# A change to a kernel

A Trainium2 kernel in raw Bass. Each change is traced through the code before it is run; then its result is given, and at the end why.

## The inputs

From the reference program:

~~~python
kernel_name = 'mk_dlrm_tower_d1_rec_r8_bd1ec0'
~~~

The reference program's inputs, by name, type and shape:

~~~text
dense_ctx: float32 [512, 16]
ids: int32 [512, 39]
tbl_0: float32 [125000, 16]
tbl_1: float32 [1000, 16]
tbl_2: float32 [125000, 16]
tbl_3: float32 [12500, 16]
tbl_4: float32 [12500, 16]
tbl_5: float32 [1250, 16]
tbl_6: float32 [1000, 16]
tbl_7: float32 [1000, 16]
tbl_8: float32 [12500, 16]
tbl_9: float32 [1250, 16]
tbl_10: float32 [125000, 16]
tbl_11: float32 [1250, 16]
tbl_12: float32 [125000, 16]
tbl_13: float32 [1250, 16]
tbl_14: float32 [1250, 16]
tbl_15: float32 [1000, 16]
tbl_16: float32 [125000, 16]
tbl_17: float32 [12500, 16]
tbl_18: float32 [12500, 16]
tbl_19: float32 [125000, 16]
tbl_20: float32 [1000, 16]
tbl_21: float32 [125000, 16]
tbl_22: float32 [1250, 16]
tbl_23: float32 [1250, 16]
tbl_24: float32 [1250, 16]
tbl_25: float32 [125000, 16]
tbl_26: float32 [125000, 16]
tbl_27: float32 [12500, 16]
tbl_28: float32 [1000, 16]
tbl_29: float32 [1000, 16]
tbl_30: float32 [1250, 16]
tbl_31: float32 [125000, 16]
tbl_32: float32 [1250, 16]
tbl_33: float32 [1000, 16]
tbl_34: float32 [1250, 16]
tbl_35: float32 [12500, 16]
tbl_36: float32 [1000, 16]
tbl_37: float32 [12500, 16]
tbl_38: float32 [12500, 16]
W_top1: float32 [272, 512]
b_top1: float32 [512]
W_top2: float32 [512, 256]
b_top2: float32 [256]
W_top3: float32 [256, 1]
L0_rec_w0: float32 [39, 39, 128]
L0_rec_w1: float32 [39, 64, 128]
L0_rec_w2: float32 [39, 64, 128]
L0_rec_b0: float32 [128]
L0_rec_b1: float32 [128]
L0_rec_b2: float32 [128]
~~~

## The kernel

This version passes the check below.

~~~python
from contextlib import ExitStack
import numpy as np
import concourse.bass as bass
from concourse import mybir
F32 = mybir.dt.float32
F32R = mybir.dt.float32r
I32 = mybir.dt.int32
ALU = mybir.AluOpType
ACT = mybir.ActivationFunctionType
AX_X = mybir.AxisListType.X
BATCH = 512
FIELDS = 39
DIM = 16
MAPS = 128
HALF = MAPS // 2
DENSE = 16
HID1, HID2 = 512, 256
P = 128
CHUNK_ROWS = 32
COLS = CHUNK_ROWS * DIM
CHUNKS = BATCH // CHUNK_ROWS
REP = 3
RF = REP * FIELDS
SLOTS = -(-CHUNK_ROWS // REP)
STORED_ROWS = 64
SHIFTS = (FIELDS + 1) // 2
L0_TILES = -(-SHIFTS // REP)
L0_ROWS = [min(REP, SHIFTS - REP * j) * FIELDS for j in range(L0_TILES)]
L12_TILES = -(-FIELDS // 2)
PAIRED_TILE = 4
TILE_FIELDS = [(f, f + 1) for f in range(0, FIELDS - 1, 2)]
TILE_FIELDS.insert(PAIRED_TILE, (FIELDS - 1, FIELDS - 1))
assert FIELDS + REP * (L0_TILES - 1) + REP - 1 <= STORED_ROWS and L12_TILES == len(TILE_FIELDS)
GROUP = 2
L0_GROUPS = -(-L0_TILES // GROUP)
L12_GROUPS = L12_TILES // GROUP
GROUPS = L0_GROUPS + 2 * L12_GROUPS
PROLOGUE = L0_GROUPS + L12_GROUPS
PRODUCT_SLOTS = 8
assert GROUPS % PRODUCT_SLOTS == 0
L0_AT, L2_AT, L1_AT = 0, L0_GROUPS, L0_GROUPS + L12_GROUPS
PROLOGUE_AT = GROUPS - PROLOGUE
SPLIT = ((1, 3, 4, 5, 6, 7, 8), (0, 1, 3, 4, 5, 6, 7))
PAIRED_GROUP = PAIRED_TILE // GROUP
assert PAIRED_TILE % GROUP == 0 and all(PAIRED_GROUP not in split for split in SPLIT)
SPLITS = len(SPLIT[0]) + 1
SPLIT_GROUPS = [sorted(split + (PAIRED_GROUP,)) for split in SPLIT]
SPLIT_TILES = [[t for g in split for t in range(GROUP * g, GROUP * (g + 1))] + [PAIRED_TILE] for split in SPLIT]
WHOLE_TILES = [[t for t in range(L12_TILES) if t not in tiles] for tiles in SPLIT_TILES]
N_SPLIT, N_WHOLE = len(SPLIT_TILES[0]), len(WHOLE_TILES[0])
PART_SLOTS = 5
PART_SLOT = [0, 1, 2, 3, 4, 0, 1, 2, 3, 4, 0, 1, 2, 3]
assert len(PART_SLOT) == 2 * len(SPLIT[0])
VECTOR_LOWS = ((2, 4, 6, 8), (1, 2, 4, 6))
GATHERS_AFTER = {(0, 1): 1, (0, 3): 1, (0, 5): 1, (0, 7): 1, (1, 0): 1, (1, 3): 1, (1, 5): 1, (1, 7): 4}
assert sum(GATHERS_AFTER.values()) == SLOTS
B_LAYERS, B_TOP1 = 0, 3
B_TOP2 = B_TOP1 + HID1 // P
W_TOP3 = B_TOP2 + HID2 // P
SMALL = W_TOP3 + HID2 // P
SELECT_AFTER = 3
WEIGHT_CUTS = [slice(0, len(SPLIT_TILES) // 2), slice(len(SPLIT_TILES) // 2, len(SPLIT_TILES))]
SELECT_IN_LOOP = 2
COPY_AFTER = 4
SELECT_AFTER = 3
WEIGHT_CUTS = [slice(0, N_SPLIT // 2), slice(N_SPLIT // 2, N_SPLIT)]
FEED_AFTER, DIRECT_AFTER = 1, 2
LOAD_TILES = 4
LOADS = L12_TILES // LOAD_TILES
STORE_AFTER = LOADS - 2
LOAD_DMAS = [2 + (q == PAIRED_TILE // LOAD_TILES) for q in range(LOADS)]
assert PAIRED_TILE % LOAD_TILES == 0
SHIFTED_LOADS = [(0, 4), (4, L0_TILES)]
def interaction_tower(nc, tables, ids_bases, x_select, w0_upper, w0_lower, w1, w2, small,
                      dense_t, w_top1, w_top2, out):
    ctx = ExitStack()
    with ctx:
        def sb(name, shape, dt=F32):
            return ctx.enter_context(nc.sbuf_tensor(name, shape, dt))
        def bank(name):
            return ctx.enter_context(nc.psum_tensor(name, [P, COLS], F32))
        def sem(name):
            return ctx.enter_context(nc.semaphore(name))
        x_dram = nc.dram_tensor("x_dram", (CHUNKS, STORED_ROWS, COLS), F32, kind="Internal").ap()
        ids_sb = sb("ids_sb", [RF, 2, CHUNKS * SLOTS], I32)
        rows_sb = sb("rows_sb", [RF, CHUNKS * SLOTS], I32)
        x_sel_r = sb("x_sel_r", [RF, REP, RF], F32R)
        w0_sb = sb("w0_sb", [RF, L0_TILES, MAPS])
        w1_whole = sb("w1_whole", [P, N_WHOLE, MAPS])
        w2_whole = sb("w2_whole", [P, N_WHOLE, MAPS])
        w1_hi = sb("w1_hi", [P, N_SPLIT, MAPS], F32R)
        w1_lo = sb("w1_lo", [P, N_SPLIT, MAPS], F32R)
        w2_hi = sb("w2_hi", [P, N_SPLIT, MAPS], F32R)
        w2_lo = sb("w2_lo", [P, N_SPLIT, MAPS], F32R)
        small_sb = sb("small_sb", [P, SMALL])
        wt1_sb = sb("wt1_sb", [P, 2, HID1])
        wt1d_sb = sb("wt1d_sb", [DENSE, HID1])
        wt2_sb = sb("wt2_sb", [P, HID1 // P, HID2])
        dense_sb = sb("dense_sb", [DENSE, BATCH])
        rows_now = sb("rows_now", [RF, SLOTS], I32)
        gathered = sb("gathered", [RF, SLOTS * DIM])
        gathered_hi = sb("gathered_hi", [RF, SLOTS * DIM], F32R)
        gathered_lo = sb("gathered_lo", [RF, SLOTS * DIM], F32R)
        x_rows = sb("x_rows", [STORED_ROWS, COLS])
        x_shifted = sb("x_shifted", [RF, L0_TILES, COLS])
        x_spread = sb("x_spread", [P, L12_TILES, COLS])
        products = sb("products", [P, PRODUCT_SLOTS, GROUP, COLS])
        highs = sb("highs", [P, PART_SLOTS, GROUP, COLS], F32R)
        lows = sb("lows", [P, PART_SLOTS, GROUP, COLS], F32R)
        paired = sb("paired", [P, COLS], F32R)
        direct01 = sb("direct01", [P, COLS])
        direct2 = sb("direct2", [P, COLS])
        feats = sb("feats", [P, 2, BATCH])
        y_sb = sb("y_sb", [1, BATCH])
        def room(tile, rows, inner, count):
            tiles = -(-inner * count // COLS)
            return x_spread[0:rows, tile:tile + tiles, :].rearrange("p a n -> p (a n)")[:, 0:inner * count].rearrange(
                "p (j s) -> p j s", s=inner)
        w0l_sb = room(0, RF, MAPS, L0_TILES)
        x_sel = room(2, RF, RF, REP)
        w1_split = room(LOAD_TILES, P, MAPS, N_SPLIT)
        w2_split = room(2 * LOAD_TILES, P, MAPS, N_SPLIT)
        hid1 = products[:, 0:2, :, :].rearrange("p a b n -> p (a b) n")
        hid2 = products[:, 2, :, :]
        x_bank = bank("x_bank")
        x1 = bank("x1")
        x2 = bank("x2")
        z0, z1, z2 = bank("z0"), bank("z1"), bank("z2")
        hid1_banks = [bank("hid1_bank0"), bank("hid1_bank1"), x1, x_bank]
        hid2_banks = [z0, z1]
        y_bank = z2
        ids_in = sem("ids_in")
        consts_in = sem("consts_in")
        w0_in = sem("w0_in")
        w_split_in = sem("w_split_in")
        w_whole_in = sem("w_whole_in")
        tower_in = sem("tower_in")
        pool_waits = sem("pool_waits")
        sp_waits = sem("sp_waits")
        rows_known = sem("rows_known")
        w0_ready = sem("w0_ready")
        w_hi_ready = sem("w_hi_ready")
        w_lo_ready = sem("w_lo_ready")
        x_sel_ready = sem("x_sel_ready")
        rows_copied = sem("rows_copied")
        gathers_done = sem("gathers_done")
        gathered_hi_made = sem("gathered_hi_made")
        gathered_lo_made = sem("gathered_lo_made")
        x_selected = sem("x_selected")
        x_copied = sem("x_copied")
        x_stored = sem("x_stored")
        x_shifted_in = [sem(f"x_shifted_in{k}") for k in range(len(SHIFTED_LOADS))]
        x_spread_in = [sem(f"x_spread_in{q}") for q in range(LOADS)]
        products_made = sem("products_made")
        his_made = sem("his_made")
        pool_lows = sem("pool_lows")
        vector_lows = sem("vector_lows")
        groups_used = sem("groups_used")
        z0_read = sem("z0_read")
        z1_read = sem("z1_read")
        z2_read = sem("z2_read")
        direct01_summed = sem("direct01_summed")
        direct2_summed = sem("direct2_summed")
        tower_mm = sem("tower_mm")
        tower_act = sem("tower_act")
        stored = sem("stored")
        block = ctx.enter_context(nc.Block())
        def group(c, place):
            return GROUPS * (c + 1) - PROLOGUE_AT + place
        def splits(c, layer):
            return SPLITS * (2 * c + 1 + layer)
        def part_made(c, layer, g):
            return splits(c, layer) + SPLIT_GROUPS[layer].index(g) + 1
        def low_made(c, layer, g):
            by_vector = g in VECTOR_LOWS[layer]
            mine = [(k, m) for k in range(2) for m in SPLIT_GROUPS[k] if (m in VECTOR_LOWS[k]) == by_vector]
            done = len(mine) * c + sum(k == 1 for k, _ in mine) + sum(q <= (layer, g) for q in mine)
            return (vector_lows if by_vector else pool_lows), done
        def part_slot(layer, g):
            return PART_SLOT[layer * len(SPLIT[0]) + SPLIT[layer].index(g)]
        def slot_freed(c, layer, g):
            if g == PAIRED_GROUP:
                return group(c, L2_AT + g) + 1 if layer else group(c - 1, L1_AT + g) + 1
            ranks = len(PART_SLOT)
            rank = layer * len(SPLIT[0]) + SPLIT[layer].index(g)
            before = max(r for r in range(rank - ranks, rank) if PART_SLOT[r % ranks] == PART_SLOT[rank])
            k, m = divmod(before % ranks, len(SPLIT[0]))
            return group(c if before >= 0 else c - 1, (L1_AT if k else L2_AT) + SPLIT[k][m]) + 1
        def low_part(engine, layer, g, at):
            if g == PAIRED_GROUP:
                u = products[HALF:P, (at + g) % PRODUCT_SLOTS, PAIRED_TILE % GROUP, :]
                hi = paired[HALF:P, :]
                lo = hi
            else:
                u = products[:, (at + g) % PRODUCT_SLOTS, :, :]
                hi = highs[:, part_slot(layer, g), :, :]
                lo = lows[:, part_slot(layer, g), :, :]
            return engine.tensor_tensor(lo, u, hi.bitcast(F32), ALU.subtract)
        def since(count, semaphore, eng):
            if not isinstance(count, int) or count > 0:
                eng.wait_ge(semaphore, count)
        @block.sync
        def _(sp):
            sp.dma_start(ids_sb[:, :, :], ids_bases).then_inc(ids_in, 16)
            sp.dma_start(x_sel, x_select).then_inc(consts_in, 16)
            sp.dma_start(w0_sb[:, :, :], w0_upper).then_inc(w0_in, 16)
            sp.dma_start(w0l_sb, w0_lower).then_inc(w0_in, 16)
            sp.dma_start(small_sb[:, :], small).then_inc(consts_in, 16)
            for part, w in ((w1_split, w1), (w2_split, w2)):
                sp.dma_start(part, w[:, 0:N_SPLIT, :]).then_inc(w_split_in, 16)
            for part, w in ((w1_whole, w1), (w2_whole, w2)):
                sp.dma_start(part[:, :, :], w[:, N_SPLIT:, :]).then_inc(w_whole_in, 16)
            def store_x(c):
                sp.wait_ge(x_copied, c + 1)
                sp.dma_start(x_dram[c], x_rows[:, :]).then_inc(x_stored, 16)
            def load_shifted(c, used=0):
                sp.wait_ge(x_stored, 16 * (c + 1))
                sp.sem_inc(sp_waits, 1)
                since(used, products_made, sp)
                for k, (t0, t1) in enumerate(SHIFTED_LOADS):
                    for r in range(REP):
                        tiles = len(range(r + REP * t0, min(SHIFTS, r + REP * t1), REP))
                        src = x_dram[c, r + REP * t0:r + REP * t0 + FIELDS, :]
                        sp.dma_start(
                            x_shifted[r * FIELDS:(r + 1) * FIELDS, t0:t0 + tiles, :],
                            bass.AP(tensor=src.tensor, offset=src.offset,
                                    ap=[[COLS, FIELDS], [REP * COLS, tiles], [1, COLS]])).then_inc(x_shifted_in[k], 16)
            def load_spread(c, q):
                t0, t1 = q * LOAD_TILES, (q + 1) * LOAD_TILES
                if t0 == PAIRED_TILE:
                    sp.dma_start(x_spread[:, t0, :],
                                 x_dram[c, TILE_FIELDS[t0][0], :].partition_broadcast(P)).then_inc(x_spread_in[q], 16)
                    t0 += 1
                for i in range(2):
                    f = TILE_FIELDS[t0][i]
                    sp.dma_start(x_spread[i * HALF:(i + 1) * HALF, t0:t1, :],
                                 x_dram[c, f:f + 2 * (t1 - t0) - 1:2, :].partition_broadcast(HALF)
                                 ).then_inc(x_spread_in[q], 16)
            store_x(0)
            load_shifted(0)
            sp.wait_ge(w0_ready, 1)
            sp.wait_ge(x_sel_ready, 1)
            for q in range(LOADS):
                if q > 0:
                    sp.wait_ge(w_lo_ready, 2 * min(q, 2))
                load_spread(0, q)
            store_x(1)
            load_shifted(1, L0_GROUPS)
            sp.dma_start(wt1_sb[:, :, :], w_top1[0:2 * P, :].rearrange("(a p) m -> p a m", p=P)).then_inc(tower_in, 16)
            sp.dma_start(wt1d_sb[:, :], w_top1[2 * P:2 * P + DENSE, :]).then_inc(tower_in, 16)
            sp.dma_start(wt2_sb[:, :, :], w_top2.rearrange("(a p) m -> p a m", p=P)).then_inc(tower_in, 16)
            sp.dma_start(dense_sb[:, :], dense_t).then_inc(tower_in, 16)
            def turn(c, more):
                for q in range(LOADS):
                    sp.wait_ge(products_made, group(c, L2_AT + (q + 1) * LOAD_TILES // GROUP))
                    load_spread(c + 1, q)
                    if more and q == STORE_AFTER:
                        store_x(c + 2)
                if more:
                    load_shifted(c + 2, group(c, L2_AT))
            with sp.Fori(0, CHUNKS - 2) as c:
                turn(c, True)
            turn(CHUNKS - 2, False)
            sp.wait_ge(tower_act, HID1 // P + HID2 // P + 1)
            sp.dma_start(out, y_sb[:, :]).then_inc(stored, 16)
            sp.wait_ge(stored, 16)
        @block.gpsimd
        def _(pool):
            def wait(semaphore, count):
                pool.wait_ge(semaphore, count)
                pool.sem_inc(pool_waits, 1)
            def take_rows(c):
                nc.gpsimd.tensor_copy(rows_now[:, :], rows_sb[:, bass.ds(c * SLOTS, SLOTS)]).then_inc(rows_copied, 1)
                wait(rows_copied, c + 1)
            def gather(slots):
                for i in slots:
                    nc.gpsimd.indirect_dma_start(
                        out=gathered[:, i * DIM:(i + 1) * DIM], out_offset=None, in_=tables,
                        in_offset=bass.IndirectOffsetOnAxis(ap=rows_now[:, i:i + 1], axis=0),
                    ).then_inc(gathers_done, 16)
            def gathered_low(c):
                since(c, x_selected, pool)
                pool.wait_ge(gathered_hi_made, c + 1)
                nc.gpsimd.tensor_tensor(gathered_lo[:, :], gathered[:, :], gathered_hi[:, :].bitcast(F32),
                                        ALU.subtract).then_inc(gathered_lo_made, 1)
            def low_parts(c, layer, at, select, gathers):
                for g in SPLIT_GROUPS[layer]:
                    if g not in VECTOR_LOWS[layer]:
                        pool.wait_ge(his_made, part_made(c, layer, g))
                        low_part(nc.gpsimd, layer, g, at).then_inc(pool_lows, 1)
                    if select and (layer, g) == (0, SPLIT[0][0]):
                        gathered_low(c + 2)
                        if gathers:
                            wait(gathered_lo_made, c + 3)
                            take_rows(c + 3)
                    if gathers and (layer, g) in GATHERS_AFTER:
                        before = sum(k for place, k in GATHERS_AFTER.items() if place < (layer, g))
                        gather(range(before, before + GATHERS_AFTER[layer, g]))
            def turn(c, more, gathers):
                low_parts(c, 0, L2_AT, more, gathers)
                low_parts(c, 1, L1_AT, more, gathers)
            wait(rows_known, 1)
            for c in range(2):
                if c > 0:
                    wait(gathered_lo_made, c)
                take_rows(c)
                gather(range(SLOTS))
                gathered_low(c)
            wait(gathered_lo_made, 2)
            take_rows(2)
            gather(range(SLOTS))
            low_parts(-1, 1, L1_AT, False, False)
            with pool.Fori(0, CHUNKS - 3) as c:
                turn(c, True, True)
            turn(CHUNKS - 3, True, False)
            turn(CHUNKS - 2, False, False)
            low_parts(CHUNKS - 1, 0, 0, False, False)
        @block.scalar
        def _(act):
            def copy_x(c):
                act.wait_ge(x_selected, c + 1)
                since(16 * c, x_stored, act)
                nc.scalar.activation(x_rows[:, :], x_bank[0:STORED_ROWS, :], ACT.Copy).then_inc(x_copied, 1)
            def gathered_high(c):
                act.wait_ge(gathers_done, 16 * SLOTS * (c + 1))
                since(c, x_selected, act)
                nc.scalar.activation(gathered_hi[:, :], gathered[:, :], ACT.Copy).then_inc(gathered_hi_made, 1)
            def feed(z, z_made, z_read, x_next, x_used, bias_at):
                act.wait_ge(groups_used, z_made)
                since(x_used, products_made, act)
                bias = small_sb[0:HALF, bias_at:bias_at + 1]
                nc.scalar.activation(x_next[0:HALF, :], z[0:HALF, :], ACT.Relu, bias=bias).then_inc(z_read, 1)
                nc.scalar.activation(x_next[HALF:P, :], z[0:HALF, :], ACT.Relu, bias=bias).then_inc(z_read, 1)
            def layer0_feed(c):
                prologue = isinstance(c, int) and c < 0
                feed(z0, L0_GROUPS if prologue else group(c, L2_AT), z0_read, x1, 0 if prologue else group(c, 0), 0)
            def layer0_direct(c):
                since(c + 1, direct01_summed, act)
                nc.scalar.activation(direct01[0:HALF, :], z0[HALF:P, :], ACT.Relu,
                                     bias=small_sb[HALF:P, 0:1]).then_inc(z0_read, 1)
            def layer1_out(c):
                feed(z1, group(c, 0), z1_read, x2, group(c - 1, L1_AT), 1)
                nc.scalar.activation(direct01[HALF:P, :], z1[HALF:P, :], ACT.Relu,
                                     bias=small_sb[HALF:P, 1:2]).then_inc(z1_read, 1)
            def layer2_out(c, at=L2_AT):
                act.wait_ge(groups_used, group(c, at + L12_GROUPS))
                act.wait_ge(direct2_summed, c + 1)
                nc.scalar.activation(direct2[:, :], z2[:, :], ACT.Relu, bias=small_sb[:, 2:3]).then_inc(z2_read, 1)
            def high_part(c, layer, g, at):
                act.wait_ge(products_made, group(c, at + g) + 1)
                since(slot_freed(c, layer, g), groups_used, act)
                slot = (at + g) % PRODUCT_SLOTS
                if g == PAIRED_GROUP:
                    src, dst = products[:, slot, PAIRED_TILE % GROUP, :], paired[:, :]
                else:
                    src, dst = products[:, slot, :, :], highs[:, part_slot(layer, g), :, :]
                nc.scalar.activation(dst, src, ACT.Copy).then_inc(his_made, 1)
            act.sem_inc(z2_read, 1)
            act.wait_ge(consts_in, 2 * 16)
            nc.scalar.activation(y_sb[0:1, 0:1], small_sb[0:1, 0:1], ACT.Relu)
            nc.scalar.activation(x_sel_r[:, :, :], x_sel, ACT.Copy).then_inc(x_sel_ready, 1)
            act.wait_ge(w_split_in, 2 * 16)
            for w, w_hi in ((w1_split, w1_hi), (w2_split, w2_hi)):
                for tiles in WEIGHT_CUTS:
                    nc.scalar.activation(w_hi[:, tiles, :], w[:, tiles, :], ACT.Copy).then_inc(w_hi_ready, 1)
            gathered_high(0)
            copy_x(0)
            gathered_high(1)
            layer0_feed(-1)
            layer0_direct(-1)
            for g in SPLIT_GROUPS[1]:
                high_part(-1, 1, g, L1_AT)
                if g == SELECT_AFTER:
                    copy_x(1)
            def turn(c, more):
                layer1_out(c)
                if more:
                    gathered_high(c + 2)
                for g in range(L12_GROUPS):
                    if g in SPLIT_GROUPS[0]:
                        high_part(c, 0, g, L2_AT)
                    if g == FEED_AFTER:
                        layer0_feed(c)
                    if g == DIRECT_AFTER:
                        layer0_direct(c)
                    if more and g == COPY_AFTER:
                        copy_x(c + 2)
                for g in SPLIT_GROUPS[1]:
                    high_part(c, 1, g, L1_AT)
                layer2_out(c)
            with act.Fori(0, CHUNKS - 2) as c:
                turn(c, True)
            turn(CHUNKS - 2, False)
            layer1_out(CHUNKS - 1)
            for g in SPLIT_GROUPS[0]:
                high_part(CHUNKS - 1, 0, g, 0)
            layer2_out(CHUNKS - 1, 0)
            act.wait_ge(tower_in, 4 * 16)
            for m in range(HID1 // P):
                act.wait_ge(tower_mm, m + 1)
                nc.scalar.activation(hid1[:, m, :], hid1_banks[m][:, :], ACT.Relu,
                                     bias=small_sb[:, B_TOP1 + m:B_TOP1 + m + 1]).then_inc(tower_act, 1)
            for m in range(HID2 // P):
                act.wait_ge(tower_mm, HID1 // P + m + 1)
                nc.scalar.activation(hid2[:, m, :], hid2_banks[m][:, :], ACT.Relu,
                                     bias=small_sb[:, B_TOP2 + m:B_TOP2 + m + 1]).then_inc(tower_act, 1)
            act.wait_ge(tower_mm, HID1 // P + HID2 // P + 1)
            nc.scalar.activation(y_sb[:, :], y_bank[0:1, :], ACT.Copy).then_inc(tower_act, 1)
        @block.vector
        def _(dve):
            dve.sem_inc(direct2_summed, 1)
            dve.wait_ge(ids_in, 16)
            nc.vector.tensor_tensor(rows_sb[:, :], ids_sb[:, 0, :], ids_sb[:, 1, :], ALU.add).then_inc(rows_known, 1)
            dve.wait_ge(w0_in, 2 * 16)
            nc.vector.tensor_tensor(w0_sb[:, :, :], w0_sb[:, :, :], w0l_sb, ALU.add).then_inc(w0_ready, 1)
            for k, (w, w_hi, w_lo) in enumerate(((w1_split, w1_hi, w1_lo), (w2_split, w2_hi, w2_lo))):
                for i, tiles in enumerate(WEIGHT_CUTS):
                    dve.wait_ge(w_hi_ready, len(WEIGHT_CUTS) * k + i + 1)
                    nc.vector.tensor_tensor(w_lo[:, tiles, :], w[:, tiles, :],
                                            w_hi[:, tiles, :].bitcast(F32), ALU.subtract).then_inc(w_lo_ready, 1)
            def multiply(c, place, groups, tiles, spread, x):
                since(group(c, place) - PRODUCT_SLOTS + groups, groups_used, dve)
                n = spread.shape[0]
                slot = place % PRODUCT_SLOTS
                made = products[0:n, slot:slot + groups, :, :].rearrange("p g t n -> p (g t) n")[:, 0:tiles, :]
                nc.vector.tensor_tensor(made, spread, x[0:n, :].unsqueeze(1).to_broadcast([n, tiles, COLS]),
                                        ALU.mult).then_inc(products_made, groups)
            def layer0_products(c, at=L0_AT):
                dve.wait_ge(x_selected, c + 2)
                for k, (first, end) in enumerate(SHIFTED_LOADS):
                    dve.wait_ge(x_shifted_in[k], 16 * REP * (c + 2))
                    t0 = first
                    while t0 < end:
                        t1 = t0
                        while t1 < end and L0_ROWS[t1] == L0_ROWS[t0]:
                            t1 += 1
                        multiply(c, at + t0 // GROUP, -(-(t1 - t0) // GROUP), t1 - t0,
                                 x_shifted[0:L0_ROWS[t0], t0:t1, :], x_bank)
                        t0 = t1
            later = []
            def low_parts():
                for c, layer, g, at in later:
                    dve.wait_ge(his_made, part_made(c, layer, g))
                    low_part(nc.vector, layer, g, at).then_inc(vector_lows, 1)
                later.clear()
            def layer_products(c, layer, at, x, loaded, sums):
                for q in range(LOADS):
                    if loaded is not None:
                        dve.wait_ge(x_spread_in[q], LOAD_DMAS[q] * 16 * loaded)
                    g = q * LOAD_TILES // GROUP
                    multiply(c, at + g, LOAD_TILES // GROUP, LOAD_TILES,
                             x_spread[:, q * LOAD_TILES:(q + 1) * LOAD_TILES, :], x)
                    low_parts()
                    later.extend((c, layer, m, at) for m in range(g, g + LOAD_TILES // GROUP)
                                 if m in VECTOR_LOWS[layer])
                    if q in sums:
                        sums[q]()
            def layer1_products(c, sums):
                dve.wait_ge(z0_read, 3 * (c + 1) + 2)
                layer_products(c, 1, L1_AT, x1, c + 2, sums)
            def layer2_products(c, sums, at=L2_AT):
                dve.wait_ge(z1_read, 3 * c + 2)
                layer_products(c, 0, at, x2, None, sums)
            def sum_direct(direct, half, c, summed):
                nc.vector.tensor_reduce(
                    feats[:, half, bass.ds(c * CHUNK_ROWS, CHUNK_ROWS)],
                    direct[:, :].rearrange("p (b d) -> p b d", d=DIM), AX_X, ALU.add).then_inc(summed, 1)
            def sum01(c):
                dve.wait_ge(z1_read, 3 * c + 3)
                dve.wait_ge(z0_read, 3 * c + 3)
                sum_direct(direct01, 0, c, direct01_summed)
            def sum2(c):
                dve.wait_ge(z2_read, c + 2)
                sum_direct(direct2, 1, c, direct2_summed)
            layer0_products(-1, PROLOGUE_AT)
            layer1_products(-1, {})
            with dve.Fori(0, CHUNKS - 1) as c:
                layer0_products(c)
                layer2_products(c, {1: lambda: sum01(c)})
                layer1_products(c, {LOADS - 1: lambda: sum2(c)})
            assert not later
            layer2_products(CHUNKS - 1, {1: lambda: sum01(CHUNKS - 1)}, 0)
            low_parts()
            sum2(CHUNKS - 1)
        @block.tensor
        def _(pe):
            def select_x(c, made=None):
                pe.wait_ge(gathered_lo_made, c + 1)
                since(c, x_copied, pe)
                if made is not None:
                    pe.wait_ge(products_made, made)
                cols = x_bank[0:RF, :].rearrange("p (b d) -> p b d", d=DIM)
                for r in range(REP):
                    k = len(range(r, CHUNK_ROWS, REP))
                    for part in (gathered_hi, gathered_lo):
                        last = nc.tensor.matmul(
                            cols[:, r:r + REP * (k - 1) + 1:REP, :], x_sel_r[:, r, :],
                            part[:, 0:k * DIM].rearrange("p (i d) -> p i d", d=DIM),
                            start=(part is gathered_hi), stop=(part is gathered_lo))
                last.then_inc(x_selected, 1)
            def layer0(c, at=L0_AT):
                for g in range(L0_GROUPS):
                    pe.wait_ge(products_made, group(c, at + g) + 1)
                    for t in range(g * GROUP, min((g + 1) * GROUP, L0_TILES)):
                        n = L0_ROWS[t]
                        last = nc.tensor.matmul(z0[:, :], w0_sb[0:n, t, :],
                                                products[0:n, (at + g) % PRODUCT_SLOTS, t % GROUP, :],
                                                start=(t == 0), stop=(t == L0_TILES - 1))
                    last.then_inc(groups_used, 1)
            def layer(c, layer, at, z, w_whole, w_hi, w_lo, between):
                def add(weights, moving, first=False, last=False):
                    return nc.tensor.matmul(z[:, :], weights, moving, start=first, stop=last)
                for g in range(L12_GROUPS):
                    slot = (at + g) % PRODUCT_SLOTS
                    if g in SPLIT[layer]:
                        pe.wait_ge(*low_made(c, layer, g))
                    else:
                        pe.wait_ge(products_made, group(c, at + g) + 1)
                    for t in reversed(range(g * GROUP, (g + 1) * GROUP)):
                        ends = dict(first=(t == GROUP - 1), last=(t == L12_TILES - GROUP))
                        if t == PAIRED_TILE:
                            pe.wait_ge(*low_made(c, layer, g))
                            k = SPLIT_TILES[layer].index(t)
                            add(w_lo[0:HALF, k, :], paired[0:HALF, :])
                            last = add(w_hi[:, k, :], paired[:, :])
                        elif g in SPLIT[layer]:
                            k = SPLIT_TILES[layer].index(t)
                            hi = highs[:, part_slot(layer, g), t % GROUP, :]
                            lo = lows[:, part_slot(layer, g), t % GROUP, :]
                            add(w_hi[:, k, :], hi, first=ends["first"])
                            add(w_lo[:, k, :], hi)
                            last = add(w_hi[:, k, :], lo, last=ends["last"])
                        else:
                            last = add(w_whole[:, WHOLE_TILES[layer].index(t), :],
                                       products[:, slot, t % GROUP, :], **ends)
                    last.then_inc(groups_used, 1)
                    if g in between:
                        between[g]()
            def layer1(c, between={}):
                layer(c, 1, L1_AT, z1, w1_whole, w1_hi, w1_lo, between)
            def layer2(c, at=L2_AT, between={}):
                layer(c, 0, at, z2, w2_whole, w2_hi, w2_lo, between)
            pe.wait_ge(x_sel_ready, 1)
            select_x(0)
            pe.wait_ge(w0_ready, 1)
            layer0(-1, PROLOGUE_AT)
            pe.wait_ge(w_whole_in, 2 * 16)
            pe.wait_ge(w_lo_ready, 2 * len(WEIGHT_CUTS))
            layer1(-1, {SELECT_AFTER: lambda: select_x(1, L0_GROUPS)})
            def turn(c, more):
                pe.wait_ge(z0_read, 3 * (c + 1))
                layer0(c)
                pe.wait_ge(z2_read, c + 1)
                layer2(c, between={SELECT_IN_LOOP: lambda: select_x(c + 2, group(c, L2_AT))} if more else {})
                pe.wait_ge(z1_read, 3 * (c + 1))
                layer1(c)
            with pe.Fori(0, CHUNKS - 2) as c:
                turn(c, True)
            turn(CHUNKS - 2, False)
            pe.wait_ge(tower_in, 4 * 16)
            for m in range(2):
                nc.tensor.matmul(hid1_banks[m][:, :], wt1d_sb[:, m * P:(m + 1) * P], dense_sb[:, :],
                                 start=True, stop=False)
            pe.wait_ge(z2_read, CHUNKS)
            layer2(CHUNKS - 1, 0)
            pe.wait_ge(direct01_summed, CHUNKS)
            pe.wait_ge(z0_read, 3 * CHUNKS)
            pe.wait_ge(z1_read, 3 * CHUNKS)
            for m in range(HID1 // P):
                cols = slice(m * P, (m + 1) * P)
                if m >= 2:
                    nc.tensor.matmul(hid1_banks[m][:, :], wt1d_sb[:, cols], dense_sb[:, :], start=True, stop=False)
                nc.tensor.matmul(hid1_banks[m][:, :], wt1_sb[:, 0, cols], feats[:, 0, :], start=False, stop=False)
            pe.wait_ge(z2_read, CHUNKS + 1)
            pe.wait_ge(direct2_summed, CHUNKS + 1)
            for m in range(HID1 // P):
                cols = slice(m * P, (m + 1) * P)
                nc.tensor.matmul(hid1_banks[m][:, :], wt1_sb[:, 1, cols], feats[:, 1, :],
                                 start=False, stop=True).then_inc(tower_mm, 1)
            for a in range(HID1 // P):
                pe.wait_ge(tower_act, a + 1)
                for m in range(HID2 // P):
                    mm = nc.tensor.matmul(hid2_banks[m][:, :], wt2_sb[:, a, m * P:(m + 1) * P],
                                          hid1[:, a, :], start=(a == 0), stop=(a == HID1 // P - 1))
                    if a == HID1 // P - 1:
                        mm.then_inc(tower_mm, 1)
            for m in range(HID2 // P):
                pe.wait_ge(tower_act, HID1 // P + m + 1)
                mm = nc.tensor.matmul(y_bank[0:1, :], small_sb[:, W_TOP3 + m:W_TOP3 + m + 1], hid2[:, m, :],
                                      start=(m == 0), stop=(m == HID2 // P - 1))
            mm.then_inc(tower_mm, 1)
def kernel(**inputs):
    import concourse.bacc as bacc
    from concourse.bass_utils import run_bass_kernel_spmd
    def arr(name):
        return np.ascontiguousarray(inputs[name])
    tables = [arr(f"tbl_{f}") for f in range(FIELDS)]
    starts = np.cumsum([0] + [t.shape[0] for t in tables[:-1]]).astype(np.int32)
    ids = arr("ids").astype(np.int32)
    padded = np.zeros((CHUNKS, SLOTS * REP, FIELDS), np.int32)
    padded[:, :CHUNK_ROWS] = ids.reshape(CHUNKS, CHUNK_ROWS, FIELDS)
    ids_laid = padded.reshape(CHUNKS, SLOTS, REP, FIELDS).transpose(2, 3, 0, 1).reshape(RF, CHUNKS * SLOTS)
    bases = np.tile(starts, REP)[:, None] + np.zeros((RF, CHUNKS * SLOTS), np.int32)
    f = np.arange(FIELDS)
    x_select = np.zeros((RF, REP, RF), np.float32)
    for r in range(REP):
        for q in range(REP):
            x_select[r * FIELDS + f, r, q * FIELDS + f] = 1
    w0 = arr("L0_rec_w0")
    upper = np.zeros((L0_TILES * REP, FIELDS, MAPS), np.float32)
    lower = np.zeros_like(upper)
    for s in range(SHIFTS):
        upper[s] = w0[f, (f + s) % FIELDS]
        if s:
            lower[s] = w0[(f + s) % FIELDS, f]
    def tiled(w):
        return np.ascontiguousarray(w.reshape(L0_TILES, RF, MAPS).transpose(1, 0, 2))
    def split_first(w, layer):
        halves = w.reshape(FIELDS, HALF, MAPS)[np.array(TILE_FIELDS)]
        order = SPLIT_TILES[layer] + WHOLE_TILES[layer]
        return np.ascontiguousarray(halves.reshape(L12_TILES, P, MAPS)[order].transpose(1, 0, 2))
    def column(name, parts):
        return np.ascontiguousarray(arr(name).reshape(parts, P).T)
    feeds = {
        "tables": np.concatenate(tables, axis=0),
        "ids_bases": np.ascontiguousarray(np.stack([ids_laid, bases], axis=1)),
        "x_select": x_select,
        "w0_upper": tiled(upper),
        "w0_lower": tiled(lower),
        "w1": split_first(arr("L0_rec_w1"), 1),
        "w2": split_first(arr("L0_rec_w2"), 0),
        "small": np.ascontiguousarray(np.concatenate([
            column("L0_rec_b0", 1), column("L0_rec_b1", 1), column("L0_rec_b2", 1),
            column("b_top1", HID1 // P), column("b_top2", HID2 // P), column("W_top3", HID2 // P)], axis=1)),
        "dense_t": np.ascontiguousarray(arr("dense_ctx").T),
        "w_top1": arr("W_top1"),
        "w_top2": arr("W_top2"),
    }
    nc = bacc.Bacc("TRN2", target_bir_lowering=False, num_devices=1)
    args = [nc.dram_tensor(f"in_{k}", a.shape, mybir.dt.from_np(a.dtype), kind="ExternalInput").ap()
            for k, a in feeds.items()]
    args.append(nc.dram_tensor("out_y", (1, BATCH), F32, kind="ExternalOutput").ap())
    interaction_tower(nc, *args)
    r = run_bass_kernel_spmd(nc, [{f"in_{k}": a for k, a in feeds.items()}], core_ids=[0])
    return r.results[0]["out_y"].reshape(BATCH, 1)
~~~

## The check

Each version is built for the chip and then run in the instruction-level simulator with its race detector on. The run must end, and the outputs must be finite and agree with the reference within bounds. A version can fail by a data race, a semaphore race, a deadlock, NaN or inf, wrong values, a read of memory that it has not written, or a refusal by the build. The simulator fills memory that was never written with NaN and refuses most reads of bytes that still belong to an earlier tile.

## Change 1, to the kernel above

~~~diff
--- before.py
+++ after.py
@@ -40,30 +40,33 @@
 assert GROUPS % PRODUCT_SLOTS == 0
 L0_AT, L2_AT, L1_AT = 0, L0_GROUPS, L0_GROUPS + L12_GROUPS
 PROLOGUE_AT = GROUPS - PROLOGUE
-SPLIT = ((1, 3, 4, 5, 6, 7, 8), (0, 1, 3, 4, 5, 6, 7))
+SPLIT = {0: (0, 1, 2), 2: (1, 3, 5, 7, 9), 1: (1, 3, 5, 7)}
 PAIRED_GROUP = PAIRED_TILE // GROUP
-assert PAIRED_TILE % GROUP == 0 and all(PAIRED_GROUP not in split for split in SPLIT)
-SPLITS = len(SPLIT[0]) + 1
-SPLIT_GROUPS = [sorted(split + (PAIRED_GROUP,)) for split in SPLIT]
-SPLIT_TILES = [[t for g in split for t in range(GROUP * g, GROUP * (g + 1))] + [PAIRED_TILE] for split in SPLIT]
-WHOLE_TILES = [[t for t in range(L12_TILES) if t not in tiles] for tiles in SPLIT_TILES]
-N_SPLIT, N_WHOLE = len(SPLIT_TILES[0]), len(WHOLE_TILES[0])
-PART_SLOTS = 5
-PART_SLOT = [0, 1, 2, 3, 4, 0, 1, 2, 3, 4, 0, 1, 2, 3]
-assert len(PART_SLOT) == 2 * len(SPLIT[0])
-VECTOR_LOWS = ((2, 4, 6, 8), (1, 2, 4, 6))
-GATHERS_AFTER = {(0, 1): 1, (0, 3): 1, (0, 5): 1, (0, 7): 1, (1, 0): 1, (1, 3): 1, (1, 5): 1, (1, 7): 4}
+assert PAIRED_TILE % GROUP == 0 and PAIRED_GROUP not in SPLIT[2] + SPLIT[1]
+TURN_ORDER = (0, 2, 1)
+TURN_SPLITS = [(layer, g) for layer in TURN_ORDER
+               for g in sorted(SPLIT[layer] + (() if layer == 0 else (PAIRED_GROUP,)))]
+TURN_PAIRED = [(2, PAIRED_GROUP), (1, PAIRED_GROUP)]
+TURN_GROUPS = [s for s in TURN_SPLITS if s not in TURN_PAIRED]
+SPLIT_GROUPS = {layer: [g for k, g in TURN_SPLITS if k == layer] for layer in TURN_ORDER}
+PLACE = {0: L0_AT, 2: L2_AT, 1: L1_AT}
+PART_SLOTS = 4
+assert len(TURN_GROUPS) % PART_SLOTS == 0
+SPLIT_TILES = {layer: [t for g in SPLIT[layer] for t in range(GROUP * g, GROUP * (g + 1))] + [PAIRED_TILE]
+               for layer in (1, 2)}
+WHOLE_TILES = {layer: [t for t in range(L12_TILES) if t not in SPLIT_TILES[layer]] for layer in (1, 2)}
+L0_SPLIT_TILES = GROUP * len(SPLIT[0])
+assert SPLIT[0] == tuple(range(len(SPLIT[0]))) and all(n == RF for n in L0_ROWS[:L0_SPLIT_TILES])
+VECTOR_LOWS = [(0, 0), (0, 1), (0, 2), (2, PAIRED_GROUP), (1, PAIRED_GROUP)]
+GATHERS_AFTER = {(2, 1): 1, (2, 3): 1, (2, 5): 1, (2, 7): 1, (2, 9): 1, (1, 1): 1, (1, 3): 1, (1, 7): 4}
 assert sum(GATHERS_AFTER.values()) == SLOTS
 B_LAYERS, B_TOP1 = 0, 3
 B_TOP2 = B_TOP1 + HID1 // P
 W_TOP3 = B_TOP2 + HID2 // P
 SMALL = W_TOP3 + HID2 // P
-SELECT_AFTER = 3
-WEIGHT_CUTS = [slice(0, len(SPLIT_TILES) // 2), slice(len(SPLIT_TILES) // 2, len(SPLIT_TILES))]
 SELECT_IN_LOOP = 2
 COPY_AFTER = 4
 SELECT_AFTER = 3
-WEIGHT_CUTS = [slice(0, N_SPLIT // 2), slice(N_SPLIT // 2, N_SPLIT)]
 FEED_AFTER, DIRECT_AFTER = 1, 2
 LOAD_TILES = 4
 LOADS = L12_TILES // LOAD_TILES
@@ -86,12 +89,14 @@
         rows_sb = sb("rows_sb", [RF, CHUNKS * SLOTS], I32)
         x_sel_r = sb("x_sel_r", [RF, REP, RF], F32R)
         w0_sb = sb("w0_sb", [RF, L0_TILES, MAPS])
-        w1_whole = sb("w1_whole", [P, N_WHOLE, MAPS])
-        w2_whole = sb("w2_whole", [P, N_WHOLE, MAPS])
-        w1_hi = sb("w1_hi", [P, N_SPLIT, MAPS], F32R)
-        w1_lo = sb("w1_lo", [P, N_SPLIT, MAPS], F32R)
-        w2_hi = sb("w2_hi", [P, N_SPLIT, MAPS], F32R)
-        w2_lo = sb("w2_lo", [P, N_SPLIT, MAPS], F32R)
+        w0_hi = sb("w0_hi", [RF, L0_SPLIT_TILES, MAPS], F32R)
+        w0_lo = sb("w0_lo", [RF, L0_SPLIT_TILES, MAPS], F32R)
+        w1_whole = sb("w1_whole", [P, len(WHOLE_TILES[1]), MAPS])
+        w2_whole = sb("w2_whole", [P, len(WHOLE_TILES[2]), MAPS])
+        w1_hi = sb("w1_hi", [P, len(SPLIT_TILES[1]), MAPS], F32R)
+        w1_lo = sb("w1_lo", [P, len(SPLIT_TILES[1]), MAPS], F32R)
+        w2_hi = sb("w2_hi", [P, len(SPLIT_TILES[2]), MAPS], F32R)
+        w2_lo = sb("w2_lo", [P, len(SPLIT_TILES[2]), MAPS], F32R)
         small_sb = sb("small_sb", [P, SMALL])
         wt1_sb = sb("wt1_sb", [P, 2, HID1])
         wt1d_sb = sb("wt1d_sb", [DENSE, HID1])
@@ -118,8 +123,8 @@
                 "p (j s) -> p j s", s=inner)
         w0l_sb = room(0, RF, MAPS, L0_TILES)
         x_sel = room(2, RF, RF, REP)
-        w1_split = room(LOAD_TILES, P, MAPS, N_SPLIT)
-        w2_split = room(2 * LOAD_TILES, P, MAPS, N_SPLIT)
+        w1_split = room(LOAD_TILES, P, MAPS, len(SPLIT_TILES[1]))
+        w2_split = room(2 * LOAD_TILES, P, MAPS, len(SPLIT_TILES[2]))
         hid1 = products[:, 0:2, :, :].rearrange("p a b n -> p (a b) n")
         hid2 = products[:, 2, :, :]
         x_bank = bank("x_bank")
@@ -139,6 +144,8 @@
         sp_waits = sem("sp_waits")
         rows_known = sem("rows_known")
         w0_ready = sem("w0_ready")
+        w0_hi_ready = sem("w0_hi_ready")
+        w0_lo_ready = sem("w0_lo_ready")
         w_hi_ready = sem("w_hi_ready")
         w_lo_ready = sem("w_lo_ready")
         x_sel_ready = sem("x_sel_ready")
@@ -167,34 +174,32 @@
         block = ctx.enter_context(nc.Block())
         def group(c, place):
             return GROUPS * (c + 1) - PROLOGUE_AT + place
-        def splits(c, layer):
-            return SPLITS * (2 * c + 1 + layer)
+        def halves(w):
+            return slice(0, w.shape[1] // 2), slice(w.shape[1] // 2, w.shape[1])
         def part_made(c, layer, g):
-            return splits(c, layer) + SPLIT_GROUPS[layer].index(g) + 1
+            return len(TURN_SPLITS) * c + len(SPLIT_GROUPS[1]) + TURN_SPLITS.index((layer, g)) + 1
         def low_made(c, layer, g):
-            by_vector = g in VECTOR_LOWS[layer]
-            mine = [(k, m) for k in range(2) for m in SPLIT_GROUPS[k] if (m in VECTOR_LOWS[k]) == by_vector]
-            done = len(mine) * c + sum(k == 1 for k, _ in mine) + sum(q <= (layer, g) for q in mine)
+            by_vector = (layer, g) in VECTOR_LOWS
+            mine = [s for s in TURN_SPLITS if (s in VECTOR_LOWS) == by_vector]
+            done = len(mine) * c + sum(k == 1 for k, _ in mine) + mine.index((layer, g)) + 1
             return (vector_lows if by_vector else pool_lows), done
         def part_slot(layer, g):
-            return PART_SLOT[layer * len(SPLIT[0]) + SPLIT[layer].index(g)]
+            return TURN_GROUPS.index((layer, g)) % PART_SLOTS
         def slot_freed(c, layer, g):
-            if g == PAIRED_GROUP:
-                return group(c, L2_AT + g) + 1 if layer else group(c - 1, L1_AT + g) + 1
-            ranks = len(PART_SLOT)
-            rank = layer * len(SPLIT[0]) + SPLIT[layer].index(g)
-            before = max(r for r in range(rank - ranks, rank) if PART_SLOT[r % ranks] == PART_SLOT[rank])
-            k, m = divmod(before % ranks, len(SPLIT[0]))
-            return group(c if before >= 0 else c - 1, (L1_AT if k else L2_AT) + SPLIT[k][m]) + 1
+            mine = TURN_PAIRED if (layer, g) in TURN_PAIRED else TURN_GROUPS
+            before = mine.index((layer, g)) - (1 if mine is TURN_PAIRED else PART_SLOTS)
+            k, m = mine[before]
+            return group(c if before >= 0 else c - 1, PLACE[k] + m) + 1
         def low_part(engine, layer, g, at):
-            if g == PAIRED_GROUP:
+            if (layer, g) in TURN_PAIRED:
                 u = products[HALF:P, (at + g) % PRODUCT_SLOTS, PAIRED_TILE % GROUP, :]
                 hi = paired[HALF:P, :]
                 lo = hi
             else:
-                u = products[:, (at + g) % PRODUCT_SLOTS, :, :]
-                hi = highs[:, part_slot(layer, g), :, :]
-                lo = lows[:, part_slot(layer, g), :, :]
+                n = RF if layer == 0 else P
+                u = products[0:n, (at + g) % PRODUCT_SLOTS, :, :]
+                hi = highs[0:n, part_slot(layer, g), :, :]
+                lo = lows[0:n, part_slot(layer, g), :, :]
             return engine.tensor_tensor(lo, u, hi.bitcast(F32), ALU.subtract)
         def since(count, semaphore, eng):
             if not isinstance(count, int) or count > 0:
@@ -207,9 +212,9 @@
             sp.dma_start(w0l_sb, w0_lower).then_inc(w0_in, 16)
             sp.dma_start(small_sb[:, :], small).then_inc(consts_in, 16)
             for part, w in ((w1_split, w1), (w2_split, w2)):
-                sp.dma_start(part, w[:, 0:N_SPLIT, :]).then_inc(w_split_in, 16)
+                sp.dma_start(part, w[:, 0:part.shape[1], :]).then_inc(w_split_in, 16)
             for part, w in ((w1_whole, w1), (w2_whole, w2)):
-                sp.dma_start(part[:, :, :], w[:, N_SPLIT:, :]).then_inc(w_whole_in, 16)
+                sp.dma_start(part[:, :, :], w[:, w.shape[1] - part.shape[1]:, :]).then_inc(w_whole_in, 16)
             def store_x(c):
                 sp.wait_ge(x_copied, c + 1)
                 sp.dma_start(x_dram[c], x_rows[:, :]).then_inc(x_stored, 16)
@@ -285,19 +290,20 @@
                                         ALU.subtract).then_inc(gathered_lo_made, 1)
             def low_parts(c, layer, at, select, gathers):
                 for g in SPLIT_GROUPS[layer]:
-                    if g not in VECTOR_LOWS[layer]:
+                    if (layer, g) not in VECTOR_LOWS:
                         pool.wait_ge(his_made, part_made(c, layer, g))
                         low_part(nc.gpsimd, layer, g, at).then_inc(pool_lows, 1)
-                    if select and (layer, g) == (0, SPLIT[0][0]):
+                    if select and (layer, g) == (2, SPLIT[2][0]):
                         gathered_low(c + 2)
                         if gathers:
                             wait(gathered_lo_made, c + 3)
                             take_rows(c + 3)
                     if gathers and (layer, g) in GATHERS_AFTER:
-                        before = sum(k for place, k in GATHERS_AFTER.items() if place < (layer, g))
+                        places = list(GATHERS_AFTER)
+                        before = sum(GATHERS_AFTER[place] for place in places[:places.index((layer, g))])
                         gather(range(before, before + GATHERS_AFTER[layer, g]))
             def turn(c, more, gathers):
-                low_parts(c, 0, L2_AT, more, gathers)
+                low_parts(c, 2, L2_AT, more, gathers)
                 low_parts(c, 1, L1_AT, more, gathers)
             wait(rows_known, 1)
             for c in range(2):
@@ -314,7 +320,7 @@
                 turn(c, True, True)
             turn(CHUNKS - 3, True, False)
             turn(CHUNKS - 2, False, False)
-            low_parts(CHUNKS - 1, 0, 0, False, False)
+            low_parts(CHUNKS - 1, 2, 0, False, False)
         @block.scalar
         def _(act):
             def copy_x(c):
@@ -350,18 +356,21 @@
                 act.wait_ge(products_made, group(c, at + g) + 1)
                 since(slot_freed(c, layer, g), groups_used, act)
                 slot = (at + g) % PRODUCT_SLOTS
-                if g == PAIRED_GROUP:
+                if (layer, g) in TURN_PAIRED:
                     src, dst = products[:, slot, PAIRED_TILE % GROUP, :], paired[:, :]
                 else:
-                    src, dst = products[:, slot, :, :], highs[:, part_slot(layer, g), :, :]
+                    n = RF if layer == 0 else P
+                    src, dst = products[0:n, slot, :, :], highs[0:n, part_slot(layer, g), :, :]
                 nc.scalar.activation(dst, src, ACT.Copy).then_inc(his_made, 1)
             act.sem_inc(z2_read, 1)
             act.wait_ge(consts_in, 2 * 16)
             nc.scalar.activation(y_sb[0:1, 0:1], small_sb[0:1, 0:1], ACT.Relu)
             nc.scalar.activation(x_sel_r[:, :, :], x_sel, ACT.Copy).then_inc(x_sel_ready, 1)
+            act.wait_ge(w0_ready, 1)
+            nc.scalar.activation(w0_hi[:, :, :], w0_sb[:, 0:L0_SPLIT_TILES, :], ACT.Copy).then_inc(w0_hi_ready, 1)
             act.wait_ge(w_split_in, 2 * 16)
             for w, w_hi in ((w1_split, w1_hi), (w2_split, w2_hi)):
-                for tiles in WEIGHT_CUTS:
+                for tiles in halves(w):
                     nc.scalar.activation(w_hi[:, tiles, :], w[:, tiles, :], ACT.Copy).then_inc(w_hi_ready, 1)
             gathered_high(0)
             copy_x(0)
@@ -373,12 +382,14 @@
                 if g == SELECT_AFTER:
                     copy_x(1)
             def turn(c, more):
+                for g in SPLIT_GROUPS[0]:
+                    high_part(c, 0, g, L0_AT)
                 layer1_out(c)
                 if more:
                     gathered_high(c + 2)
                 for g in range(L12_GROUPS):
-                    if g in SPLIT_GROUPS[0]:
-                        high_part(c, 0, g, L2_AT)
+                    if g in SPLIT_GROUPS[2]:
+                        high_part(c, 2, g, L2_AT)
                     if g == FEED_AFTER:
                         layer0_feed(c)
                     if g == DIRECT_AFTER:
@@ -392,8 +403,8 @@
                 turn(c, True)
             turn(CHUNKS - 2, False)
             layer1_out(CHUNKS - 1)
-            for g in SPLIT_GROUPS[0]:
-                high_part(CHUNKS - 1, 0, g, 0)
+            for g in SPLIT_GROUPS[2]:
+                high_part(CHUNKS - 1, 2, g, 0)
             layer2_out(CHUNKS - 1, 0)
             act.wait_ge(tower_in, 4 * 16)
             for m in range(HID1 // P):
@@ -413,9 +424,12 @@
             nc.vector.tensor_tensor(rows_sb[:, :], ids_sb[:, 0, :], ids_sb[:, 1, :], ALU.add).then_inc(rows_known, 1)
             dve.wait_ge(w0_in, 2 * 16)
             nc.vector.tensor_tensor(w0_sb[:, :, :], w0_sb[:, :, :], w0l_sb, ALU.add).then_inc(w0_ready, 1)
+            dve.wait_ge(w0_hi_ready, 1)
+            nc.vector.tensor_tensor(w0_lo[:, :, :], w0_sb[:, 0:L0_SPLIT_TILES, :],
+                                    w0_hi[:, :, :].bitcast(F32), ALU.subtract).then_inc(w0_lo_ready, 1)
             for k, (w, w_hi, w_lo) in enumerate(((w1_split, w1_hi, w1_lo), (w2_split, w2_hi, w2_lo))):
-                for i, tiles in enumerate(WEIGHT_CUTS):
-                    dve.wait_ge(w_hi_ready, len(WEIGHT_CUTS) * k + i + 1)
+                for i, tiles in enumerate(halves(w)):
+                    dve.wait_ge(w_hi_ready, 2 * k + i + 1)
                     nc.vector.tensor_tensor(w_lo[:, tiles, :], w[:, tiles, :],
                                             w_hi[:, tiles, :].bitcast(F32), ALU.subtract).then_inc(w_lo_ready, 1)
             def multiply(c, place, groups, tiles, spread, x):
@@ -452,7 +466,7 @@
                              x_spread[:, q * LOAD_TILES:(q + 1) * LOAD_TILES, :], x)
                     low_parts()
                     later.extend((c, layer, m, at) for m in range(g, g + LOAD_TILES // GROUP)
-                                 if m in VECTOR_LOWS[layer])
+                                 if (layer, m) in VECTOR_LOWS)
                     if q in sums:
                         sums[q]()
             def layer1_products(c, sums):
@@ -460,7 +474,7 @@
                 layer_products(c, 1, L1_AT, x1, c + 2, sums)
             def layer2_products(c, sums, at=L2_AT):
                 dve.wait_ge(z1_read, 3 * c + 2)
-                layer_products(c, 0, at, x2, None, sums)
+                layer_products(c, 2, at, x2, None, sums)
             def sum_direct(direct, half, c, summed):
                 nc.vector.tensor_reduce(
                     feats[:, half, bass.ds(c * CHUNK_ROWS, CHUNK_ROWS)],
@@ -476,6 +490,8 @@
             layer1_products(-1, {})
             with dve.Fori(0, CHUNKS - 1) as c:
                 layer0_products(c)
+                later.extend((c, 0, g, L0_AT) for g in SPLIT[0])
+                low_parts()
                 layer2_products(c, {1: lambda: sum01(c)})
                 layer1_products(c, {LOADS - 1: lambda: sum2(c)})
             assert not later
@@ -498,8 +514,19 @@
                             part[:, 0:k * DIM].rearrange("p (i d) -> p i d", d=DIM),
                             start=(part is gathered_hi), stop=(part is gathered_lo))
                 last.then_inc(x_selected, 1)
-            def layer0(c, at=L0_AT):
+            def layer0(c, at=L0_AT, split=True):
                 for g in range(L0_GROUPS):
+                    if split and g in SPLIT[0]:
+                        pe.wait_ge(*low_made(c, 0, g))
+                        for i in range(GROUP):
+                            t = g * GROUP + i
+                            hi = highs[0:RF, part_slot(0, g), i, :]
+                            lo = lows[0:RF, part_slot(0, g), i, :]
+                            for w, part in ((w0_hi, hi), (w0_lo, hi), (w0_hi, lo)):
+                                last = nc.tensor.matmul(z0[:, :], w[:, t, :], part,
+                                                        start=(t == 0 and w is w0_hi and part is hi), stop=False)
+                        last.then_inc(groups_used, 1)
+                        continue
                     pe.wait_ge(products_made, group(c, at + g) + 1)
                     for t in range(g * GROUP, min((g + 1) * GROUP, L0_TILES)):
                         n = L0_ROWS[t]
@@ -539,13 +566,14 @@
             def layer1(c, between={}):
                 layer(c, 1, L1_AT, z1, w1_whole, w1_hi, w1_lo, between)
             def layer2(c, at=L2_AT, between={}):
-                layer(c, 0, at, z2, w2_whole, w2_hi, w2_lo, between)
+                layer(c, 2, at, z2, w2_whole, w2_hi, w2_lo, between)
             pe.wait_ge(x_sel_ready, 1)
             select_x(0)
             pe.wait_ge(w0_ready, 1)
-            layer0(-1, PROLOGUE_AT)
+            layer0(-1, PROLOGUE_AT, False)
             pe.wait_ge(w_whole_in, 2 * 16)
-            pe.wait_ge(w_lo_ready, 2 * len(WEIGHT_CUTS))
+            pe.wait_ge(w_lo_ready, 2 * 2)
+            pe.wait_ge(w0_lo_ready, 1)
             layer1(-1, {SELECT_AFTER: lambda: select_x(1, L0_GROUPS)})
             def turn(c, more):
                 pe.wait_ge(z0_read, 3 * (c + 1))
@@ -628,7 +656,7 @@
         "w0_upper": tiled(upper),
         "w0_lower": tiled(lower),
         "w1": split_first(arr("L0_rec_w1"), 1),
-        "w2": split_first(arr("L0_rec_w2"), 0),
+        "w2": split_first(arr("L0_rec_w2"), 2),
         "small": np.ascontiguousarray(np.concatenate([
             column("L0_rec_b0", 1), column("L0_rec_b1", 1), column("L0_rec_b2", 1),
             column("b_top1", HID1 // P), column("b_top2", HID2 // P), column("W_top3", HID2 // P)], axis=1)),
~~~

### Trace

1. Hunks in order.
 - Constants: `SPLIT` becomes a dict with layer 0 at (0,1,2), layer 2 at (1,3,5,7,9) and layer 1 at (1,3,5,7). `TURN_SPLITS`, `TURN_GROUPS`, `TURN_PAIRED`, `PLACE`, `VECTOR_LOWS` and `GATHERS_AFTER` follow; `PART_SLOTS` goes 5 to 4.
 - SBUF: `w0_hi` and `w0_lo` are new; the whole and split weight buffers and the `room` views are resized.
 - Semaphores `w0_hi_ready` and `w0_lo_ready` are new.
 - Helpers: `halves`, `part_made`, `low_made`, `part_slot`, `slot_freed`, `low_part`.
 - SP: the cuts of the weight loads.
 - Pool: low parts of layers 2 and 1; new gather order.
 - ScalarE: `w0_hi`, layer 0 highs at the turn's start, a tail with layer 2 highs only.
 - VectorE: `w0_lo`, layer 0 lows.
 - TensorE: a split form of `layer0` into `z0`.
 - Host: key 2 for `w2`.

2. Constants. `L0_TILES`=7, with rows 117 six times and then 78; `L0_GROUPS`=4, `L12_GROUPS`=10, `GROUPS`=24, `PROLOGUE_AT`=10. `TURN_SPLITS` has 14 entries: (0,0),(0,1),(0,2) at 0..2; (2,1),(2,2),(2,3),(2,5),(2,7),(2,9) at 3..8; (1,1),(1,2),(1,3),(1,5),(1,7) at 9..13. `TURN_GROUPS` has 12, divisible by 4. The gathers sum to 7+4=11=`SLOTS`, and every key is a group that the Pool loop visits. The asserts hold.

3. Space. Per partition, the weights went from 35,840 bytes to 10,240+20,480+6,144=36,864, which adds 1,024. `highs` and `lows` lose one 4,096-byte slot each. The total shrinks. PSUM banks are unchanged.

4. Weight loads. `SPLIT_TILES[1]` has 9 tiles and `SPLIT_TILES[2]` has 11; the whole sets have 11 and 9. The slice `w[:, w.shape[1] - part.shape[1]:, :]` starts at 9 for `w1` and 11 for `w2`, as `split_first` lays them out. The views take x_spread tiles 4..6 and 8..10, inside loads 1 and 2, whose waits `w_lo_ready, 2 * min(q, 2)` cover two cuts per weight. No byte is left unwritten.

5. Who writes `w0_hi` and `w0_lo` before `layer0` reads them? ScalarE waits `w0_ready`, writes `w0_hi` and increments `w0_hi_ready`; VectorE waits for it, writes `w0_lo` and increments `w0_lo_ready`; TensorE has `pe.wait_ge(w0_lo_ready, 1)` before the first turn. VectorE's `w0_sb` sum increments `w0_ready` on completion; ScalarE waits for that before it increments `w0_hi_ready`, so VectorE's wait for `w0_hi_ready` orders its own later read too. The prologue passes `False` and uses `w0_sb` alone. The chain closes.

6. Operands of the layer 0 split. `products[0:117, ...]`, `highs[0:117, ...]` and `w0_hi` start at partition 0, the high and low parts are written as F32R, and the matmuls take 117 rows and 512 columns, one bank. `start` is true only for t=0 with `w0_hi` and `hi`; `stop` comes with t=6 in group 3, the plain form. One group in `z0` opens once, as the Trainium skill's PSUM page requires of an accumulation group's first matmul.

7. Does a slot get overwritten early? The slots are index mod 4. `slot_freed(0,0,0)`: before=-4, `mine[-4]`=(1,1), c-1=-1, `group(-1,15)+1`=6, which is the prologue's layer 1 group 1 after four layer 0 groups and group 0. For (2,3) the predecessor is (0,0) of the same turn, and for (1,7) it is (2,9). Each is consumed earlier on TensorE. The lows follow the highs through `his_made`, so they inherit this order.

8. Counts of `his_made`, prologue and turns. ScalarE makes 5 highs in the prologue: `part_made(-1,1,1)`=-14+5+9+1=1 and (1,7) gives 5. Turn 0: (0,0) gives 6, (2,1) gives 9, (1,7) gives 19; ScalarE runs layer 0, layer 2, layer 1, 3+6+5=14, in that order. Turn 7 begins at 5+98+1=104 by both counts. After turn 14 the semaphore stands at 5+14·15=215.

9. Does layer 0's low work block VectorE within a turn? `low_parts()` follows all four layer 0 multiplies and waits only for ScalarE's first three highs. Those need products already made and layer 1 groups of the previous turn. `vector_lows` starts at 1 after the prologue; `low_made(0,0,0)`=0+1+0+1=2 agrees. The turns run.

10. The tail. Is the count still right when layer 0 is absent? ScalarE runs `for g in SPLIT_GROUPS[2]: high_part(CHUNKS - 1, 2, g, 0)`: six increments, 216 to 221. No `high_part(15, 0, ...)` exists, because chunk 16 does not. `part_made` still places (2,1) after three layer 0 entries: 14·15+5+3+1=219, not 216. Pool's `low_parts(CHUNKS - 1, 2, 0, False, False)` therefore waits for 219 on (2,1), and for 224 on (2,9), which is above the largest value reachable.

11. Does ScalarE reach 219 at all? Its fourth tail high is g=5, `TURN_GROUPS` index 5, predecessor (0,1), so it waits `groups_used >= group(15,1)+1`. With `at`=0 that count is layer 2's tail group 1 on TensorE. Group 1 is split: `pe.wait_ge(*low_made(15,2,1))` asks `pool_lows` for 9·15+4+0+1=140, and Pool stands at 139, holding for `his_made` 219. ScalarE stops at 218. Pool waits on ScalarE, ScalarE on TensorE, TensorE on Pool.

12. Independently, VectorE's tail paired low (2,2) waits `his_made` at 210+5+4+1=220, and TensorE would want `vector_lows` at 75+1+3+1=80, where only 76+1=77 can ever occur. Even without the cycle, no later increment supplies these.

13. Before the tail, the product slots: places run 0..23 mod 8, and each slot is released by `groups_used` after the high and the low have been read, since TensorE waits for `low_made`. No race appears earlier.

14. Weighing. The space, weight, slot and turn counts agree up to chunk 15. The tail's wait targets are three too high on every schedule, as the absolute numbering counts layer 0 highs that the tail never makes. The forecast is a hang in the last layer 2 pass.

Verdict before the run: it deadlocks (chance of passing: 3 in 100).

### Result

The version deadlocked.

~~~text
DeadlockException: Deadlock detected!
simulate(): machine quiescent with 47 timeline(s) still parked — deadlock:
  core 0 I-1388: parked on SemWait { wait: SyncWait { sync_type: semaphore, id: 131, ant_name: Some("pool_lows"), wait_mode: sem_ge_imm, wait_value: Some(140), wait_reg: None }, receive_overhead_ns: 29 }
  core 0 I-1468: parked on Dev
~~~

## Trying a fix

Steps 10 to 12 found it. The message's `pool_lows` 140 is TensorE's wait for tail group (2,1), while Pool, at 139, waits for `his_made` 219. That count includes three absent layer 0 highs, and `low_made` repeats the slip for `vector_lows`. The second parked line is cut.

~~~diff
--- before.py
+++ after.py
@@ -177,10 +177,14 @@
         def halves(w):
             return slice(0, w.shape[1] // 2), slice(w.shape[1] // 2, w.shape[1])
+        def absent(c, entries):
+            tail = isinstance(c, int) and c == CHUNKS - 1
+            return sum(k == 0 for k, _ in entries) if tail else 0
         def part_made(c, layer, g):
-            return len(TURN_SPLITS) * c + len(SPLIT_GROUPS[1]) + TURN_SPLITS.index((layer, g)) + 1
+            return (len(TURN_SPLITS) * c + len(SPLIT_GROUPS[1]) + TURN_SPLITS.index((layer, g)) + 1
+                    - absent(c, TURN_SPLITS))
         def low_made(c, layer, g):
             by_vector = (layer, g) in VECTOR_LOWS
             mine = [s for s in TURN_SPLITS if (s in VECTOR_LOWS) == by_vector]
-            done = len(mine) * c + sum(k == 1 for k, _ in mine) + mine.index((layer, g)) + 1
+            done = len(mine) * c + sum(k == 1 for k, _ in mine) + mine.index((layer, g)) + 1 - absent(c, mine)
             return (vector_lows if by_vector else pool_lows), done
         def part_slot(layer, g):
~~~

Tail targets become `his_made` 216 to 221, `pool_lows` 140 to 144 and `vector_lows` 77, exactly the increments issued; earlier chunks keep their counts. `slot_freed` still names absent or shifted places in the tail, but its thresholds, up to `group(15, 5) + 1`, come after the true last use and depend only on earlier highs, so they are safe and reachable. Remaining risks are a race or value error that the deadlock hid; none shows in the printed code. Chance of passing: 90 in 100.

The patched version passed the check.

The run bears out the cause and the forecast: with reachable targets the tail ends, and no hidden fault appeared, though the patched version was not run on a chip. It cures the numbering, adds no order and gives up no part of the change. `slot_freed` could still be mended: tail group 9 waits for `group(15, 5) + 1`, although (2,1) sits at place 1 there, since it uses `PLACE[2]` where `at` is 0. That wait is late but safe.

## Why change 1 failed

The rule, from the code, is that a `wait_ge` target must be reachable by the increments made. Before the change, the tail's split layer came first in each turn's numbering, so nothing was missing in front of it; layer 0's entries now precede it. A chip would stop too: the Trainium skill's page on debugging hangs lists unsatisfiable semaphore waits as a cause (not run).

The trace in hindsight. The forecast was right. Step 10 decided it, and step 11 gave the cycle.

Step 9: "all four layer 0 multiplies" is false: `layer0_products` makes three multiplies for the four groups, as the first covers two. Its conclusion stands.

Step 12 holds for both targets. Without the Pool cycle ScalarE would reach 219 with g=5, but g=7 needs products that VectorE makes only after its low, which waits for 220. That second fault is gone in the patched version, whose targets are 217 and 77.

Step 14: "The tail's wait targets are three too high" is too wide: `pool_lows` 140 is the correct target; only those on `his_made` and `vector_lows` are three too high.

The passing run settles the doubt about the tail; it shows nothing on chip timing.

To carry over. When a change adds a stage to a loop's running semaphore count, recount the absolute wait targets of any peeled tail that omits that stage, comparing each with the increments the tail really makes.
